# A change to a kernel

A Trainium2 kernel in Tile for eight cores. Each change is traced through the code before it is run; then its result is given, and at the end why.

## The inputs

From the reference program:

~~~python
kernel_name = 'mk_conv_attn_hybrid_d2_conv_nhwc1024_r4_ac42e3'
~~~

The reference program's inputs, by name, type and shape, before any split over the cores:

~~~text
x: bfloat16 [16, 16, 16, 256]
L0_conv_t: bfloat16 [16]
L0_conv_weights1: bfloat16 [16, 16, 16, 2]
L0_conv_ke_weights: bfloat16 [4, 8, 32]
L0_conv_ke_bias: bfloat16 [1, 1, 32]
L1_attn_W_q: bfloat16 [256, 256]
L1_attn_W_k: bfloat16 [256, 256]
L1_attn_W_v: bfloat16 [256, 256]
L1_attn_W_o: bfloat16 [256, 256]
L1_ffn_router_w: bfloat16 [256, 8]
L1_ffn_w_fc: bfloat16 [8, 256, 1024]
L1_ffn_w_proj: bfloat16 [8, 1024, 256]
~~~

## The kernel

This version passes the check below. Parts that the changes do not touch are left out, as marked.

~~~python
import math
import ml_dtypes
import numpy as np
import concourse.bass as bass
import concourse.tile as tile
from concourse import mybir
W = 96
F32 = mybir.dt.float32
BF16 = mybir.dt.bfloat16
ALU = mybir.AluOpType
AF = mybir.ActivationFunctionType
AX = mybir.AxisListType
NEG = -1.0e30
def input_shard_spec():
    return {"x": (("core_a", "core_b", "hbm"), None, None, None)}
def _consts():
    P = 128
    l = np.arange(256)
    m = np.arange(16)
    ang = 2 * np.pi * np.outer(l, m) / 256.0
    F = np.concatenate([np.cos(ang), -np.sin(ang)], axis=1)
    sc = np.where(m == 0, 1.0, 2.0) / 256.0
    Gr = (np.cos(ang) * sc).T
    Gi = (-np.sin(ang) * sc).T
    Gi[0] = 0.0
    G = np.concatenate([Gr, Gi], axis=0)
    q = np.arange(P)
# ... lines 28 to 38 stand in the diff
    gm = (q[:, None] // 8 == q[None, :] // 8) / 8.0
    half = 16
    fr = np.exp(np.float32(-math.log(10000.0)) * np.arange(half, dtype=np.float32) / np.float32(half)).astype(np.float32)
    ct = np.zeros((32, 3))
    ct[:, 0] = np.concatenate([fr, fr])
    ct[:, 1] = np.concatenate([np.zeros(16), np.full(16, 0.25)])
    ct[:, 2] = np.concatenate([np.zeros(16), np.full(16, np.pi / 2)])
    em = np.zeros((P, 16))
    k = np.arange(32)
# ... lines 48 to 54 stand in the diff
    P = 128
    can, cbn, cfn, ctn = _consts()
    ca_d = nc.inline_tensor(can, name="cst_a")
    cb_d = nc.inline_tensor(cbn, name="cst_b")
    cf_d = nc.inline_tensor(cfn, name="cst_f")
    ct_d = nc.inline_tensor(ctn, name="cst_t")
    out = outs[0]
    PE = mybir.EngineType.PE
    from contextlib import ExitStack, nullcontext
    with ExitStack() as st:
        cp = st.enter_context(tc.sbuf_pool(name="cp", bufs=1))
        wp = st.enter_context(tc.sbuf_pool(name="wp", bufs=1))
        sp = st.enter_context(tc.sbuf_pool(name="sp", bufs=2))
        ps = st.enter_context(tc.psum_pool(name="ps", bufs=2))
        pz = st.enter_context(tc.psum_pool(name="pz", bufs=1))
        def psum(tag, shape, dt, name):
            return (ps if tag in "abh" else pz).tile(shape, dt, name=name, tag=tag)
        x = []
        xv = ins["x"].rearrange("b t i c -> (b t i) c").rearrange("(n p) c -> p n c", p=P)
        def load(eng, shape, dt, src, name, pool=cp):
# ... lines 75 to 81 stand in the diff
        w8 = cp.tile([P, 16, 16, 2], BF16, name="w8")
        nc.sync.dma_start(out=w8[:].rearrange("p o x r -> p (o x r)"),
                          in_=ins["L0_conv_weights1"].rearrange("i o x r -> i (o x r)").partition_broadcast(8))
        cf = load(nc.sync, [P, cfn.shape[1]], F32, cf_d[:, :], "cf")
        keb = load(nc.sync, [32, 32], BF16, ins["L0_conv_ke_weights"].rearrange("h c m -> (h c) m"), "keb")
        kbb = load(nc.sync, [P, 32], BF16,
                   ins["L0_conv_ke_bias"].rearrange("a b m -> (a b m)").partition_broadcast(P), "kbb")
        Wqk = {}
        for nm in ("o", "q", "k", "v"):
# ... lines 91 to 115 stand in the diff
        WBA = cp.tile([P, 16, 4, 16], BF16, name="WBA")
        ab8 = cp.tile([P, 16, 16], BF16, name="ab8")
        awb = cp.tile([P, 2, 16], BF16, name="awb")
        rn = cp.tile([P, 16, 2], F32, name="rn")
        def timestep():
            v = nc.vector
            a_ = cp.tile([32, 16], F32, name="a_")
            u_ = cp.tile([32, 16], F32, name="u_")
            r_ = cp.tile([32, 16], F32, name="r_")
            v.tensor_scalar(a_[:], tb[:], freq, None, ALU.mult)
            yield
            v.tensor_scalar(u_[:], a_[:], 1.0 / (2 * math.pi), ph4, ALU.mult, ALU.add)
            yield
            MAGIC = 12582912.0
            v.tensor_scalar(u_[:], u_[:], MAGIC, None, ALU.add)
            yield
            v.tensor_scalar(u_[:], u_[:], MAGIC, None, ALU.subtract)
            yield
            C1 = 6.28125
            C2 = float(np.float32(np.round((2 * math.pi - C1) * 2**21) / 2**21))
            C3 = 2 * math.pi - C1 - C2
            src = a_
            for c in (C1, C2, C3):
                v.scalar_tensor_tensor(r_[:], u_[:], -c, src[:], ALU.mult, ALU.add)
                src = r_
                yield
            v.tensor_scalar(r_[:], r_[:], phs, 3.1415925, ALU.add, ALU.min)
            yield
            v.tensor_scalar(r_[:], r_[:], -3.1415925, None, ALU.max)
            nc.scalar.activation(E[:], r_[:], AF.Sin)
        kef = cp.tile([32, 32], F32, name="kef")
        def conv_weights():
# ... lines 148 to 154 stand in the diff
            return pt
        def conv_weights2(pt):
            nc.vector.tensor_tensor(wt[:].rearrange("p h x r -> p h (x r)"), pt[:],
                                    kbb[:].unsqueeze(1).to_broadcast([P, 2, 32]), ALU.add)
        w8r = w8[:].rearrange("p o x r -> p (x r) o")
        def expand(t):
            if t == 1:
                nc.scalar.activation(WBD[:, :, t, :], w8r, AF.Copy, scale=tm[:, t:t + 1])
            else:
                nc.vector.tensor_scalar(WBD[:, :, t, :], w8r, tm[:, t:t + 1], None, ALU.mult)
        a8 = cp.tile([P, 16, 16], F32, name="a8")
        sq8 = cp.tile([P, 16, 16, 2], F32, name="sq8")
        def abs_weights():
            nc.scalar.activation(sq8[:], w8[:], AF.Square)
        def abs_weights2():
            nc.gpsimd.tensor_tensor(a8[:], sq8[:, :, :, 0], sq8[:, :, :, 1], ALU.add)
        def expand_abs():
            for t in range(4):
                nc.vector.tensor_scalar(WBA[:, :, t, :], ab8[:], tm[:, t:t + 1], None, ALU.mult)
        def conv_norm():
            sq = cp.tile([P, 2, 16, 2], F32, name="sq")
            nc.vector.tensor_tensor(sq[:], wt[:], wt[:], ALU.mult)
            aw = cp.tile([P, 2, 16], F32, name="aw")
            nc.vector.tensor_tensor(aw[:], sq[:, :, :, 0], sq[:, :, :, 1], ALU.add)
# ... lines 179 to 185 stand in the diff
                    nc.tensor.matmul(pn[r, xx, :], WBA[r, xx].rearrange("p t o -> p (t o)"), awb[r, :, xx],
                                     start=True, stop=True)
            nc.vector.tensor_scalar(rn[:], pn[:], 1e-12, 1.0, ALU.add, ALU.max)
            nc.vector.reciprocal(rn[:], rn[:])
        WoT = cp.tile([P, 2, 256], BF16, name="WoT")
        A = cp.tile([P, 2, 256], BF16, name="A")
# ... lines 192 to 201 stand in the diff
        def router_b(pR):
            for k in range(2):
                nc.vector.scalar_tensor_tensor(Rc[:, k, :], pR[:], -1.0 / 256, Rf[:, k, :], ALU.mult, ALU.add)
# ... lines 205 to 236 stand in the diff
                    for ek in range(2):
                        nc.tensor.matmul(pBR[:, dk, :], Wqk["v"][:, ek, dk * 128:(dk + 1) * 128], WRhl[:, h, ek, :],
                                         start=(i == 0), stop=(i == 3))
                        i += 1
            nc.vector.tensor_copy(B[:, :, 256:264], pBR[:])
        def weight_products0():
            pw = psum("h", [P, 2, 256], BF16, "pw")
            for ek in range(2):
                for dk in range(2):
                    nc.tensor.transpose(pw[:, dk, ek * 128:(ek + 1) * 128], Wqk["o"][:, ek, dk * 128:(dk + 1) * 128], ident)
            nc.scalar.copy(WoT[:], pw[:])
        def weight_products1():
            pA = psum("h", [P, 2, 256], F32, "pA")
            for dk in range(2):
                for ek in range(2):
                    nc.tensor.matmul(pA[:, dk, :], Wqk["q"][:, ek, dk * 128:(dk + 1) * 128], Wqk["k"][:, ek, :],
                                     start=(ek == 0), stop=(ek == 1))
            nc.scalar.activation(A[:], pA[:], AF.Copy, scale=1.0 / 16)
        def weight_products2():
            pB = psum("h", [P, 2, 256], F32, "pB")
            for dk in range(2):
                for ek in range(2):
# ... lines 259 to 377 stand in the diff
            bs = sp.tile([P, 2, 6], F32, name="bs2")
            for n in range(2):
                nc.vector.bn_stats(bs[:, n, :], src[n])
            for n in range(2):
# ... lines 382 to 388 stand in the diff
            nc.vector.scalar_tensor_tensor(nmr[:], mv[:, 1, 0:1], -1.0, rs[:, 1:2], ALU.mult, ALU.mult)
            nc.vector.tensor_scalar(dst[:, 0, :], src[0], mv[:, 0, 0:1], rs[:, 0:1], ALU.subtract, ALU.mult)
            nc.scalar.activation(dst[:, 1, :], src[1], AF.Identity, bias=nmr[:], scale=rs[:, 1:2])
        T2s, lgs, Ms = {}, {}, {}
# ... lines 393 to 399 stand in the diff
            xn = cp.tile([P, 2, 256], BF16, name=f"xn{b}")
            rs1 = cp.tile([P, 2], F32, name=f"rs1{b}")
            src = [t[:] for t in pc]
            mv = ln_stats(src, rs1, f"1{b}")
            yield
            ln_apply(src, xn, mv, rs1, f"1{b}")
            T1 = cp.tile([P, 2, 256], F32, name=f"T1{b}")
            for n in range(2):
# ... lines 408 to 414 stand in the diff
                for k in range(2):
# ... lines 416 to 423 stand in the diff
            for dk in range(2):
                for k in range(2):
                    nc.tensor.matmul(pu[dk][:], A[:, k, dk * 128:(dk + 1) * 128], xnT[:, k, :],
                                     start=(k == 0), stop=(k == 1))
            nc.scalar.copy(uT[:, 0, :], pu[0][:])
            nc.vector.tensor_copy(uT[:, 1, :], pu[1][:])
            yield
            def values(n):
                pv = psum(tg, [P, 264], F32, "pv")
                for k in range(2):
# ... lines 434 to 441 stand in the diff
                for k in range(2):
                    nc.tensor.matmul(pS[qt][:, :kv], uT[:, k, qt * 128:(qt + 1) * 128],
                                     xnT[:, k, :kv], start=False, stop=(k == 1))
            values(1)
            yield
            T2 = cp.tile([P, 2, 256], F32, name=f"T2{b}")
            lg = cp.tile([P, 2, 8], F32, name=f"lg{b}")
            nmx, pr, sm, rsm, prT, pO = {}, {}, {}, {}, {}, {}
            for qt in (1, 0):
                kv = 128 * (qt + 1)
                nmx[qt] = sp.tile([P, 1], F32, name="nmx")
                nc.vector.tensor_reduce(nmx[qt][:], pS[qt][:, :kv], AX.X, ALU.max, negate=True)
                pr[qt] = sp.tile([P, 256], BF16, name="pr")
                sm[qt] = sp.tile([P, 1], F32, name="sm")
                exps[b] = nc.scalar.activation(pr[qt][:, :kv], pS[qt][:, :kv], AF.Exp, bias=nmx[qt][:],
                                               accum_out=sm[qt][:])
            yield
            for qt in (1, 0):
                kv = 128 * (qt + 1)
                rsm[qt] = sp.tile([P, 1], F32, name="rsm")
                nc.vector.reciprocal(rsm[qt][:], sm[qt][:])
                pT = psum(tg, [P, 256], BF16, "pT")
                for kt in range(qt + 1):
                    nc.tensor.transpose(pT[:, kt * 128:(kt + 1) * 128], pr[qt][:, kt * 128:(kt + 1) * 128], ident)
                prT[qt] = sp.tile([P, 256], BF16, name="prT")
# ... lines 467 to 477 stand in the diff
        exps, tls, Cs, wss = {}, {}, {}, {}
        def route_stage(b):
            tg = "ab"[b]
            T2, lg = T2s[b], lgs[b]
            top = cp.tile([P, 2, 8], F32, name=f"top{b}")
            tix = cp.tile([P, 2, 8], mybir.dt.uint32, name=f"tix{b}")
            for n in (1, 0):
                nc.vector.max(top[:, n, :], lg[:, n, :])
            xn2 = cp.tile([P, 2, 256], BF16, name=f"xn2{b}")
            rs2 = cp.tile([P, 2], F32, name=f"rs2{b}")
            src = [T2[:, 0, :], T2[:, 1, :]]
            mv = ln_stats(src, rs2, f"2{b}")
            for n in (1, 0):
                nc.vector.max_index(tix[:, n, :], top[:, n, :], lg[:, n, :])
            OH = cp.tile([P, 2, 2, 8], F32, name=f"OH{b}")
            nc.vector.tensor_tensor(OH[:], e8.unsqueeze(1).unsqueeze(1).to_broadcast([P, 2, 2, 8]),
                                    tix[:, :, 0:2].unsqueeze(3).to_broadcast([P, 2, 2, 8]), ALU.is_equal)
            M = cp.tile([P, 2, 8], BF16, name=f"M{b}")
            nc.vector.tensor_tensor(M[:], OH[:, :, 0, :], OH[:, :, 1, :], ALU.add)
            pp = psum(tg, [P, 2, 8], F32, "pp")
            nc.tensor.matmul(pp[:].rearrange("p a b -> p (a b)"), tri, M[:].rearrange("p a b -> p (a b)"),
                             start=True, stop=False, skip_group_check=True)
            nc.tensor.matmul(pp[:, 1, :], ones, M[:, 0, :], start=False, stop=True, skip_group_check=True)
            P1 = cp.tile([P, 2, 8], F32, name=f"P1{b}")
            nc.vector.scalar_tensor_tensor(P1[:], pp[:], 1.0, M[:], ALU.add, ALU.mult)
            Pm = cp.tile([P, 2, 8, W], BF16, name=f"Pm{b}")
            def onehot(e0, e1):
                for n in range(2):
                    nc.vector.tensor_tensor(Pm[:, n, e0:e1], iota1.unsqueeze(1).to_broadcast([P, e1 - e0, W]),
                                            P1[:, n, e0:e1].unsqueeze(2).to_broadcast([P, e1 - e0, W]), ALU.is_equal)
            onehot(0, 2)
            ln_apply(src, xn2, mv, rs2, f"2{b}")
            Ms[b] = (xn2, Pm)
            yield
            dl = cp.tile([P, 2], F32, name=f"dl{b}")
            nc.vector.tensor_tensor(dl[:], top[:, :, 0], top[:, :, 1], ALU.subtract)
            nc.vector.tensor_tensor(dl[:], dl[:], rs2[:], ALU.mult)
            th = cp.tile([P, 2], F32, name=f"th{b}")
            nc.scalar.activation(th[:], dl[:], AF.Tanh, scale=0.5)
            cw = cp.tile([P, 2, 2], F32, name=f"cw{b}")
            nc.vector.tensor_scalar(cw[:, :, 0], th[:], 0.5, 0.5, ALU.mult, ALU.add)
            nc.vector.tensor_scalar(cw[:, :, 1], th[:], -0.5, 0.5, ALU.mult, ALU.add)
            nc.vector.tensor_tensor(OH[:], OH[:], cw[:].unsqueeze(3).to_broadcast([P, 2, 2, 8]), ALU.mult)
            Cb = cp.tile([P, 2, 8], BF16, name=f"C{b}")
            nc.vector.tensor_tensor(Cb[:], OH[:, :, 0, :], OH[:, :, 1, :], ALU.add)
            for e in range(2, 8, 2):
                onehot(e, e + 2)
            Cs[b] = Cb
        def slot_weights(b):
            xn2, Pm = Ms[b]
            pws = psum("g", [W, 8], F32, "pws")
            for e in range(8):
                for n in range(2):
                    nc.tensor.matmul(pws[:, e:e + 1], Pm[:, n, e, :], Cs[b][:, n, e:e + 1], start=(n == 0), stop=(n == 1))
            ws = cp.tile([W, 8], F32, name=f"ws{b}")
            nc.vector.tensor_copy(ws[:], pws[:])
            wss[b] = ws
        xes, PTs, hTs, yTs, accs = {}, {}, {}, {}, {}
        def gather(s):
            b, e = divmod(s, 8)
            xn2, Pm = Ms[b]
            pg = psum("g", [P, 2, 2 * W], F32, "pgt")
            for k in range(2):
                for n in range(2):
                    nc.tensor.matmul(pg[:, k, :], xn2[:, n, k * 128:(k + 1) * 128],
                                     Pm[:, n, e:e + 2, :].rearrange("p e w -> p (e w)"), start=(n == 0), stop=(n == 1))
            xe = sp.tile([P, 2, 2 * W], BF16, name="xe")
            nc.vector.tensor_copy(xe[:], pg[:])
            for i in range(2):
                xes[s + i] = xe[:, :, i * W:(i + 1) * W]
        def weights_t(s):
            b, e = divmod(s, 8)
            Pm = Ms[b][1]
            ptr = psum("ab"[s // 8], [W, 2, 2, 128], BF16, "ptr")
            for i in range(2):
                for n in range(2):
                    nc.tensor.transpose(ptr[:, i, n, :], Pm[:, n, e + i, :], ident)
            PT = sp.tile([W, 2, 2, 128], BF16, name="PT")
# ... lines 556 to 558 left out
        def fc(s, hb):
            e = s % 8
            if hb == 0:
                hTs[s] = sp.tile([P, 8, W], BF16, name="hT")
            ph = psum("h", [P, 4, W], F32, "ph")
            for f4 in range(4):
                f = hb * 4 + f4
                for k in range(2):
                    nc.tensor.matmul(ph[:, f4, :], wfc[e][:, k, f * 128:(f + 1) * 128], xes[s][:, k, :],
                                     start=(k == 0), stop=(k == 1))
            with nullcontext():
                nc.scalar.activation(hTs[s][:, hb * 4:hb * 4 + 4, :], ph[:], AF.Gelu)
        def proj(s):
            e = s % 8
            py = psum("a", [P, 2, W], F32, "py")
            for dd in range(2):
                for f in range(8):
                    nc.tensor.matmul(py[:, dd, :], wpj[e][:, f, dd * 128:(dd + 1) * 128], hTs[s][:, f, :],
                                     start=(f == 0), stop=(f == 7))
            yT = sp.tile([P, 2, W], BF16, name="yT")
            nc.vector.tensor_copy(yT[:], py[:])
            yTs[s] = yT
        def proj_direct(s):
            e = s % 8
            py = psum("a", [W, 256], F32, "pyd")
            for f in range(8):
                nc.tensor.matmul(py[:], hTs[s][:, f, :], wpj[e][:, f, :], start=(f == 0), stop=(f == 7))
            y = sp.tile([W, 256], BF16, name="y")
            nc.vector.tensor_scalar(y[:], py[:], wss[s // 8][:, e:e + 1], None, ALU.mult)
            yTs[s] = y
        def yback(s):
            pyt = psum("ab"[s // 8], [W, 256], BF16, "pyt")
            for dd in range(2):
                nc.tensor.transpose(pyt[:, dd * 128:(dd + 1) * 128], yTs[s][:, dd, :], ident)
            y = sp.tile([W, 256], BF16, name="y")
            nc.vector.tensor_scalar(y[:], pyt[:], wss[s // 8][:, s % 8:s % 8 + 1], None, ALU.mult)
            yTs[s] = y
        def scatter(s):
            b, e = divmod(s, 8)
            if e == 0:
                accs[b] = psum("acc", [P, 2, 256], F32, "acc")
            acc = accs[b]
            for n in range(2):
                nc.tensor.matmul(acc[:, n, :], PTs[s][:, n, :], yTs[s][:], start=(e == 0 and n == 0), stop=(e == 7),
                                 skip_group_check=True)
        def send(b):
            acc, T2 = accs[b], T2s[b]
            mine = cp.tile([P, 2, 256], BF16, name=f"mine{b}")
            for n in range(2):
                nc.vector.tensor_tensor(mine[:, n, :], acc[:, n, :], T2[:, n, :], ALU.add)
            ev = cp.tile([P, 8, 2, 256], BF16, name=f"every{b}")
            with tc.collective(replica_groups=[list(range(8))], shared_outs=[ev[:]], sems=1) as cc:
                (recv,) = cc.sems
                cc.remote_dma_broadcast_einops(ev[:], mine[:], remote_sem=recv, repeat="R p n f -> S p R n f")
                cc.wait_inc(recv, 16, acquire=[ev[:]])
            of = out.rearrange("b t i c -> (b t i) c").rearrange("(r b n p) c -> b p r n c", r=8, b=2, p=P)
            for r in range(8):
                (nc.sync if r % 2 == 0 else nc.scalar).dma_start(out=of[b][:, r], in_=ev[:, r])
        def step(s):
            if s < 16:
                fc(s, 0)
                fc(s, 1)
            if s % 2 == 1 and s + 1 < 16:
                gather(s + 1)
            if 2 <= s < 18:
                if s - 2 < 15:
                    yback(s - 2)
            if s % 2 == 0 and s < 16:
                weights_t(s)
            if 1 <= s < 17:
                (proj if s - 1 < 15 else proj_direct)(s - 1)
            if 2 <= s < 18:
                scatter(s - 2)
        V_, S_, G_ = mybir.EngineType.DVE, mybir.EngineType.Activation, mybir.EngineType.Pool
        with tc.manual_schedule(engines={PE, V_, S_, G_}):
# ... lines 634 to 646 stand in the diff
            nc.gpsimd.tensor_copy(kef[:], keb[:])
            nc.gpsimd.tensor_copy(Rf[:], Rb[:])
            nc.scalar.preload_act_table(AF.Sqrt)
            pt = [None]
# ... lines 651 to 709 stand in the diff
        with tc.manual_schedule(engines={PE}):
            for s in range(10):
                if s == 7:
                    slot_weights(1)
                step(s)
        send(0)
        with tc.manual_schedule(engines={PE}):
            for s in range(10, 18):
                step(s)
        send(1)
~~~

## The check

Each version is built for the chip and then run in the instruction-level simulator with its race detector on. The run must end, and the outputs must be finite and agree with the reference within bounds. A version can fail by a data race, a semaphore race, a deadlock, NaN or inf, wrong values, a read of memory that it has not written, or a refusal by the build. The simulator fills memory that was never written with NaN and refuses most reads of bytes that still belong to an earlier tile. Tile gives a tile its slot at its first write; tiles of one tag take their slots in the order in which the code first writes them, while other ready work may be reordered; a deadlock over slots is found when the kernel is built.

## Change 1, to the kernel above

~~~diff
--- before.py
+++ after.py
@@ -28,11 +28,12 @@
     cmask = np.concatenate([np.zeros((P, P)), np.where(q[None, :] <= q[:, None], 0.0, NEG)], axis=1)
     tri = (q[:, None] < q[None, :]).astype(np.float64)
     Fp = F.reshape(2, P, 32).transpose(1, 0, 2).reshape(P, 64)
-    Gz = np.zeros((P, 2, 256))
-    for n in range(2):
-        Gz[32 * n:32 * n + 32, n] = G
-    GT = Gz[:64].reshape(64, 2, 2, P).transpose(3, 2, 1, 0).reshape(P, 256)
-    Gz = Gz.reshape(P, 512)
+    Gz = np.zeros((P, 4, 256))
+    for g in range(4):
+        Gz[32 * g:32 * g + 32, g] = G
+    GT = np.tile(G.reshape(32, 2, P).transpose(2, 1, 0), (1, 1, 4)).reshape(P, 256)
+    gb = (q[:, None] // 32 == np.arange(4)[None, :])
+    Gz = Gz.reshape(P, 1024)
     io = np.tile(np.arange(1, W + 1)[None, :], (P, 1))
     ca = np.concatenate([np.eye(P), Fp], axis=1).astype(ml_dtypes.bfloat16)
     cb = np.concatenate([Gz, cmask, tri, np.ones((P, P)), GT, io], axis=1).astype(ml_dtypes.bfloat16)
@@ -48,7 +49,7 @@
     em[:32] = (k[:, None] // 8 == np.arange(16)[None, :] % 4)
     tm = ((q[:, None] // 16) % 4 == np.arange(4)[None, :])
     e8 = np.tile(np.arange(8)[None, :], (P, 1))
-    cf = np.concatenate([gm, em, tm, e8], axis=1).astype(np.float32)
+    cf = np.concatenate([gm, em, tm, e8, gb], axis=1).astype(np.float32)
     return ca, cb, cf, ct.astype(np.float32)
 def kernel(tc, ins, outs):
     nc = tc.nc
@@ -75,7 +76,8 @@
             t = pool.tile(shape, dt, name=name)
             eng.dma_start(out=t[:], in_=src)
             return t
-        x.append(load(nc.sync, [P, 2, 256], BF16, xv[:, 0:2, :], "x0"))
+        xa = load(nc.sync, [P, 2, 2, 256], BF16, xv.rearrange("p (b n) c -> p b n c", b=2), "xa")
+        x = [xa[:, 0], xa[:, 1]]
         ca = load(nc.sync, [P, can.shape[1]], BF16, ca_d[:, :], "ca")
         tb = load(nc.sync, [32, 16], BF16, ins["L0_conv_t"][:].partition_broadcast(32), "tb")
         ct = load(nc.sync, [32, 3], F32, ct_d[:, :], "ct")
@@ -91,25 +93,25 @@
             Wqk[nm] = load(nc.gpsimd, [P, 2, 256], BF16, ins["L1_attn_W_" + nm].rearrange("(k p) d -> p k d", p=P), "W" + nm)
         Rb = load(nc.sync, [P, 2, 8], BF16, ins["L1_ffn_router_w"].rearrange("(k p) e -> p k e", p=P), "Rb")
         cb = load(nc.sync, [P, cbn.shape[1]], BF16, cb_d[:, :], "cb")
-        x.append(load(nc.sync, [P, 2, 256], BF16, xv[:, 2:4, :], "x1"))
         wfc, wpj = [], []
         for e in range(8):
             wfc.append(load(nc.sync, [P, 2, 1024], BF16, ins["L1_ffn_w_fc"][e].rearrange("(k p) f -> p k f", p=P), f"wfc{e}", wp))
             wpj.append(load(nc.sync, [P, 8, 256], BF16, ins["L1_ffn_w_proj"][e].rearrange("(k p) d -> p k d", p=P), f"wpj{e}", wp))
         ident = ca[:, 0:128]
         Fm = ca[:, 128:192].rearrange("p (k m) -> p k m", k=2)
-        Gz = cb[0:64, 0:512].rearrange("p (n l) -> p n l", n=2)
-        cmask = cb[:, 512:768]
-        tri = cb[:, 768:896]
-        ones = cb[:, 896:1024]
-        GT = cb[:, 1024:1280].rearrange("p (k n m) -> p k n m", k=2, n=2)
-        iota1 = cb[:, 1280:1280 + W]
+        Gz = cb[:, 0:1024].rearrange("p (g l) -> p g l", g=4)
+        cmask = cb[:, 1024:1280]
+        tri = cb[:, 1280:1408]
+        ones = cb[:, 1408:1536]
+        GT = cb[:, 1536:1792].rearrange("p (k m) -> p k m", k=2)
+        iota1 = cb[:, 1792:1792 + W]
         gm = cf[:, 0:128]
         em = cf[0:32, 128:144]
         tm = cf[:, 144:148]
         e8 = cf[:, 148:156]
+        gb = cf[:, 156:160]
         freq, ph4, phs = ct[:, 0:1], ct[:, 1:2], ct[:, 2:3]
-        mh = cp.tile([P, 2], F32, name="mh")
+        mh = cp.tile([P, 4], F32, name="mh")
         E = cp.tile([32, 16], F32, name="E")
         wt = cp.tile([P, 2, 16, 2], F32, name="wt")
         WBD = cp.tile([P, 32, 4, 16], BF16, name="WBD")
@@ -148,7 +150,7 @@
             Em = cp.tile([32, 16, 16], F32, name="Em")
             nc.vector.tensor_tensor(Em[:], E[:].unsqueeze(2).to_broadcast([32, 16, 16]),
                                     em.unsqueeze(1).to_broadcast([32, 16, 16]), ALU.mult)
-            pt = psum("g", [P, 2, 32], F32, "pt")
+            pt = psum("acc", [P, 2, 32], F32, "pt")
             for h in range(2):
                 nc.tensor.matmul(pt[:, h, :], Em[:].rearrange("k t i -> k (t i)")[:, h * 128:(h + 1) * 128], kef[:],
                                  start=True, stop=True)
@@ -179,7 +181,7 @@
             nc.scalar.activation(awb[:], aw[:], AF.Sqrt)
             nc.scalar.preload_act_table(AF.Exp)
         def conv_norm2():
-            pn = psum("g", [P, 16, 2], F32, "pn")
+            pn = psum("acc", [P, 16, 2], F32, "pn")
             for xx in range(16):
                 for g in range(2):
                     r = slice(64 * g, 64 * g + 64)
@@ -192,10 +194,10 @@
         B = cp.tile([P, 2, 264], BF16, name="B")
         Rc = cp.tile([P, 2, 8], F32, name="Rc")
         Rhl = cp.tile([P, 2, 16], BF16, name="Rhl")
-        GRhl = cp.tile([64, 2, 16], BF16, name="GRhl")
+        GRhl = cp.tile([P, 4, 16], BF16, name="GRhl")
         Rf = cp.tile([P, 2, 8], F32, name="Rf")
         def router_a():
-            pR = psum("g", [P, 8], F32, "pR")
+            pR = psum("acc", [P, 8], F32, "pR")
             for k in range(2):
                 nc.tensor.matmul(pR[:], ones, Rb[:, k, :], start=(k == 0), stop=(k == 1))
             return pR
@@ -205,32 +207,33 @@
             nc.vector.tensor_copy(Rhl[:, :, 0:8], Rc[:])
             nc.vector.tensor_tensor(Rhl[:, :, 8:16], Rc[:], Rhl[:, :, 0:8], ALU.subtract)
         def router_c():
-            pGR = psum("g", [64, 2, 8], F32, "pGR")
-            for n in range(2):
-                i = 0
-                for h in range(2):
-                    for k in range(2):
-                        nc.tensor.matmul(pGR[:, n, :], GT[:, k, n, :], Rhl[:, k, 8 * h:8 * h + 8],
-                                         start=(i == 0), stop=(i == 3))
-                        i += 1
-            pWR = psum("acc", [P, 2, 16], F32, "pWR")
+            pGR = psum("acc", [P, 8], F32, "pGR")
+            i = 0
+            for h in range(2):
+                for k in range(2):
+                    nc.tensor.matmul(pGR[:], GT[:, k, :], Rhl[:, k, 8 * h:8 * h + 8], start=(i == 0), stop=(i == 3))
+                    i += 1
+            pWR = psum("b", [P, 2, 16], F32, "pWR")
             for ek in range(2):
                 for dk in range(2):
                     nc.tensor.matmul(pWR[:, ek, :], Wqk["o"][:, dk, ek * 128:(ek + 1) * 128], Rhl[:, dk, :],
                                      start=(dk == 0), stop=(dk == 1))
             return pGR, pWR
         WR = cp.tile([P, 2, 8], F32, name="WR")
+        GR = cp.tile([P, 4, 8], F32, name="GR")
         wrh = cp.tile([P, 2, 8], F32, name="wrh")
         WRhl = cp.tile([P, 2, 2, 8], BF16, name="WRhl")
         def router_d(pGR, pWR):
             nc.vector.tensor_copy(wrh[:], pWR[:, :, 0:8])
-            nc.vector.tensor_copy(GRhl[:, :, 0:8], pGR[:])
+            gbb = gb.unsqueeze(2).to_broadcast([P, 4, 8])
+            nc.vector.tensor_tensor(GR[:], pGR[:].unsqueeze(1).to_broadcast([P, 4, 8]), gbb, ALU.mult)
             nc.vector.tensor_tensor(WR[:], pWR[:, :, 8:16], wrh[:], ALU.add)
-            nc.vector.tensor_tensor(GRhl[:, :, 8:16], pGR[:], GRhl[:, :, 0:8], ALU.subtract)
+            nc.vector.tensor_copy(GRhl[:, :, 0:8], GR[:])
+            nc.vector.tensor_tensor(GRhl[:, :, 8:16], GR[:], GRhl[:, :, 0:8], ALU.subtract)
             nc.vector.tensor_copy(WRhl[:, 0], WR[:])
             nc.vector.tensor_tensor(WRhl[:, 1], WR[:], WRhl[:, 0], ALU.subtract)
         def router_e():
-            pBR = psum("g", [P, 2, 8], F32, "pBR")
+            pBR = psum("acc", [P, 2, 8], F32, "pBR")
             for dk in range(2):
                 i = 0
                 for h in range(2):
@@ -259,119 +262,127 @@
                     nc.tensor.matmul(pB[:, dk, :], Wqk["v"][:, ek, dk * 128:(dk + 1) * 128], WoT[:, ek, :],
                                      start=(ek == 0), stop=(ek == 1))
             nc.scalar.copy(B[:, :, 0:256], pB[:])
-        T1s, TLs = {}, {}
-        def conv_px(b):
-            px = psum("ab"[b], [P, 2, 256], BF16, "px")
-            for k in range(2):
-                for n in range(2):
-                    nc.tensor.transpose(px[:, k, n * 128:(n + 1) * 128], x[b][:, n, k * 128:(k + 1) * 128], ident)
-            return px
-        def conv_front(b, px, fill=lambda: None):
-            tg = "ab"[b]
-            xT = cp.tile([P, 2, 256], BF16, name=f"xT{b}")
-            gst = cp.tile([P, 2, 2], F32, name=f"gst{b}")
-            bs = sp.tile([P, 2, 6], F32, name="bs")
-            for k in range(2):
-                nc.vector.bn_stats(bs[:, k, :], px[:, k, :])
-            nc.scalar.copy(xT[:], px[:])
+        xT = cp.tile([P, 2, 2, 256], BF16, name="xT")
+        def conv_px():
+            pxs = []
+            for b in range(2):
+                px = psum("ab"[b], [P, 2, 256], BF16, "px")
+                for k in range(2):
+                    for n in range(2):
+                        nc.tensor.transpose(px[:, k, n * 128:(n + 1) * 128], x[b][:, n, k * 128:(k + 1) * 128], ident)
+                pxs.append(px)
+            return pxs
+        def conv_front(pxs, fill):
+            gst = cp.tile([P, 2, 2, 2], F32, name="gst")
+            bs = cp.tile([P, 2, 2, 6], F32, name="bs")
+            for b in range(2):
+                for k in range(2):
+                    nc.vector.bn_stats(bs[:, b, k, :], pxs[b][:, k, :])
+                nc.scalar.copy(xT[:, b], pxs[b][:])
+            for b in range(2):
+                for k in range(2):
+                    nc.vector.bn_aggr(gst[:, b, k, :], bs[:, b, k, :])
+                    fill()
+            gs4 = gst[:].rearrange("p b k s -> p (b k) s")
+            g2 = cp.tile([P, 4], F32, name="g2")
+            nc.vector.tensor_tensor(g2[:], gs4[:, :, 0], gs4[:, :, 0], ALU.mult)
             fill()
-            for k in range(2):
-                nc.vector.bn_aggr(gst[:, k, :], bs[:, k, :])
-                fill()
-            g2 = cp.tile([P, 2], F32, name=f"g2{b}")
-            nc.vector.tensor_tensor(g2[:], gst[:, :, 0], gst[:, :, 0], ALU.mult)
-            fill()
-            nc.vector.tensor_tensor(gst[:, :, 1], gst[:, :, 1], g2[:], ALU.add)
+            nc.vector.tensor_tensor(gs4[:, :, 1], gs4[:, :, 1], g2[:], ALU.add)
             for _ in range(5):
                 fill()
-            return xT, gst
-        def conv_pg(b, gst):
-            pg = psum("ab"[b], [P, 2, 2], F32, "pg")
-            nc.tensor.matmul(pg[:].rearrange("p a b -> p (a b)"), gm, gst[:].rearrange("p a b -> p (a b)"),
+            return gs4
+        def conv_pg(gs4):
+            pg = psum("g", [P, 4, 2], F32, "pg")
+            nc.tensor.matmul(pg[:].rearrange("p a b -> p (a b)"), gm, gs4.rearrange("p a b -> p (a b)"),
                              start=True, stop=True)
             return pg
-        def conv_front2(b, pg, fill=lambda: None):
-            gs = cp.tile([P, 2, 2], F32, name=f"gs{b}")
+        def conv_front2(pg, fill):
+            gs = cp.tile([P, 4, 2], F32, name="gs")
             nc.vector.tensor_copy(gs[:], pg[:])
-            gv = cp.tile([P, 2], F32, name=f"gv{b}")
+            gv = cp.tile([P, 4], F32, name="gv")
             nc.vector.tensor_tensor(gv[:], gs[:, :, 0], gs[:, :, 0], ALU.mult)
             nc.vector.scalar_tensor_tensor(gv[:], gs[:, :, 1], 1e-5, gv[:], ALU.add, ALU.subtract)
-            grs = cp.tile([P, 2], F32, name=f"grs{b}")
+            grs = cp.tile([P, 4], F32, name="grs")
             nc.gpsimd.tensor_tensor(grs[:], gv[:], mh[:], ALU.pow)
-            nm = cp.tile([P, 2, 2], BF16, name=f"nm{b}")
+            nm = cp.tile([P, 2, 4], BF16, name="nm")
             nc.vector.tensor_scalar(nm[:, 0, :], gs[:, :, 0], -1.0, None, ALU.mult)
             nc.vector.scalar_tensor_tensor(nm[:, 1, :], gs[:, :, 0], -1.0, nm[:, 0, :], ALU.mult, ALU.subtract)
             fill()
-            Fs = cp.tile([P, 2, 32], BF16, name=f"Fs{b}")
-            for k in range(2):
-                nc.vector.tensor_scalar(Fs[:, k, :], Fm[:, k, :], grs[:, k:k + 1], None, ALU.mult)
+            Fs = cp.tile([P, 2, 2, 32], BF16, name="Fs")
+            for b in range(2):
+                nc.vector.tensor_tensor(Fs[:, b], Fm, grs[:, 2 * b:2 * b + 2].unsqueeze(2).to_broadcast([P, 2, 32]),
+                                        ALU.mult)
             return nm, Fs
-        def conv_mid(b, xT, nm, Fs):
-            tg = "ab"[b]
-            pf = psum(tg, [P, 2, 2, 16], F32, "pf")
-            first = True
-            for j in range(2):
-                for k in range(2):
-                    nc.tensor.matmul(pf[:].rearrange("p n r x -> p n (r x)"), nm[:, j, k:k + 1].to_broadcast([P, P]),
-                                     Fs[:, k, :].unsqueeze(1).to_broadcast([P, 2, 32]), start=first, stop=False,
-                                     skip_group_check=True)
-                    first = False
-            for n in range(2):
-                for k in range(2):
-                    nc.tensor.matmul(pf[:, n].rearrange("p r x -> p (r x)"), xT[:, k, n * 128:(n + 1) * 128], Fs[:, k, :],
-                                     start=False, stop=(k == 1), skip_group_check=True)
+        def conv_mid(nm, Fs):
+            pf = psum("g", [P, 2, 2, 2, 16], F32, "pf")
+            for b in range(2):
+                first = True
+                for j in range(2):
+                    for k in range(2):
+                        nc.tensor.matmul(pf[:, b].rearrange("p n r x -> p n (r x)"),
+                                         nm[:, j, 2 * b + k:2 * b + k + 1].to_broadcast([P, P]),
+                                         Fs[:, b, k, :].unsqueeze(1).to_broadcast([P, 2, 32]),
+                                         start=(first and b == 0), stop=False, skip_group_check=True)
+                        first = False
+                for n in range(2):
+                    for k in range(2):
+                        nc.tensor.matmul(pf[:, b, n].rearrange("p r x -> p (r x)"), xT[:, b, k, n * 128:(n + 1) * 128],
+                                         Fs[:, b, k, :], start=False, stop=(k == 1), skip_group_check=True)
             return pf
-        def conv_mid2(b, pf):
-            tg = "ab"[b]
-            Z = cp.tile([P, 16, 6], BF16, name=f"Z{b}")
-            t1 = cp.tile([P, 2, 2, 16], F32, name=f"t1{b}")
-            t2 = cp.tile([P, 2, 2, 16], F32, name=f"t2{b}")
+        Z = cp.tile([P, 16, 3, 2, 2], BF16, name="Z")
+        def conv_mid2(pf):
+            t1 = cp.tile([P, 2, 2, 2, 16], F32, name="t1")
+            t2 = cp.tile([P, 2, 2, 2, 16], F32, name="t2")
             wre = wt[:, :, :, 0].unsqueeze(2).to_broadcast([P, 2, 2, 16])
             wim = wt[:, :, :, 1].unsqueeze(2).to_broadcast([P, 2, 2, 16])
-            nc.vector.tensor_tensor(t1[:], pf[:], wre, ALU.mult)
-            nc.vector.tensor_tensor(t2[:], pf[:], wim, ALU.mult)
-            zv = Z[:].rearrange("p x q -> p q x")
-            nc.vector.tensor_tensor(zv[:, 2:4, :], t1[:, :, 0, :], t2[:, :, 1, :], ALU.subtract)
-            nc.vector.tensor_tensor(zv[:, 4:6, :], t1[:, :, 1, :], t2[:, :, 0, :], ALU.add)
-            nc.vector.scalar_tensor_tensor(zv[:, 0:2, :], t1[:, :, 1, :], -1.0, t2[:, :, 0, :], ALU.mult, ALU.subtract)
-            return Z
-        def conv_mix(b, Z, po, x0, x1):
-            for xx in range(x0, x1):
+            for b in range(2):
+                nc.vector.tensor_tensor(t1[:, b], pf[:, b], wre, ALU.mult)
+                nc.vector.tensor_tensor(t2[:, b], pf[:, b], wim, ALU.mult)
+            zv = Z[:].rearrange("p x c b h -> p c b h x")
+            nc.vector.tensor_tensor(zv[:, 1], t1[:, :, :, 0, :], t2[:, :, :, 1, :], ALU.subtract)
+            nc.vector.tensor_tensor(zv[:, 2], t1[:, :, :, 1, :], t2[:, :, :, 0, :], ALU.add)
+            nc.vector.scalar_tensor_tensor(zv[:, 0], t1[:, :, :, 1, :], -1.0, t2[:, :, :, 0, :], ALU.mult, ALU.subtract)
+        def conv_mix(po):
+            for xx in range(16):
                 for ri in range(2):
                     for g in range(2):
                         r = slice(64 * g, 64 * g + 64)
-                        nc.tensor.matmul(po[r, xx, :], WBD[r, 2 * xx + ri].rearrange("p t o -> p (t o)"),
-                                         Z[r, xx, 2 - 2 * ri:6 - 2 * ri], start=(ri == 0), stop=(ri == 1))
-        def conv_back(b, xT, po):
-            tg = "ab"[b]
-            xb = x[b]
-            OF = cp.tile([P, 2, 2, 16], BF16, name=f"OF{b}")
-            nc.vector.tensor_tensor(OF[:], po[:].rearrange("p x (r h) -> p h r x", r=2),
-                                    rn[:].rearrange("p x h -> p h x").unsqueeze(2).to_broadcast([P, 2, 2, 16]), ALU.mult)
-            yield
-            pot = psum(tg, [64, 128], BF16, "pot")
-            nc.tensor.transpose(pot[:], OF[:].rearrange("p h r x -> p (h r x)"), ident)
-            OFT = cp.tile([64, 128], BF16, name=f"OFT{b}")
+                        nc.tensor.matmul(po[r, xx], WBD[r, 2 * xx + ri].rearrange("p t o -> p (t o)"),
+                                         Z[r, xx, 1 - ri:3 - ri].rearrange("p c b h -> p (c b h)"),
+                                         start=(ri == 0), stop=(ri == 1))
+        def conv_back(po):
+            OF = cp.tile([P, 2, 2, 2, 16], BF16, name="OF")
+            pov = po[:].rearrange("p x (r b h) -> p b h r x", r=2, b=2)
+            rnb = rn[:].rearrange("p x h -> p h x").unsqueeze(2).to_broadcast([P, 2, 2, 16])
+            for b in range(2):
+                nc.vector.tensor_tensor(OF[:, b], pov[:, b], rnb, ALU.mult)
+            yield
+            pot = psum("g", [P, P], BF16, "pot")
+            nc.tensor.transpose(pot[:], OF[:].rearrange("p b h r x -> p (b h r x)"), ident)
+            OFT = cp.tile([P, P], BF16, name="OFT")
             nc.vector.tensor_copy(OFT[:], pot[:])
-            pc = [psum("ah"[n] if b == 0 else tg, [P, 256], F32, "pc") for n in range(2)]
-            for n in range(2):
-                nc.tensor.matmul(pc[n][:], ident, xb[:, n, :], start=True, stop=False)
-            yield
-            for n in range(2):
-                nc.tensor.matmul(pc[n][:], OFT[:], Gz[:, n, :], start=False, stop=True)
+            pc = {}
+            for b in range(2):
+                pc[b] = [psum("ab"[b], [P, 256], F32, "pc") for n in range(2)]
+                for n in range(2):
+                    nc.tensor.matmul(pc[b][n][:], ident, x[b][:, n, :], start=True, stop=False)
+            yield
+            for b in range(2):
+                for n in range(2):
+                    nc.tensor.matmul(pc[b][n][:], OFT[:], Gz[:, 2 * b + n, :], start=False, stop=True)
             yield pc, OFT
-        def token_logits(b, xT, OFT):
-            tl = psum("acc" if b == 0 else "b", [P, 2, 8], F32, "tlp")
-            for n in range(2):
+        def token_logits(OFT):
+            tl = psum("g", [P, 4, 8], F32, "tlp")
+            for g in range(4):
+                b, n = divmod(g, 2)
                 for k in range(2):
                     for h in range(2):
-                        nc.tensor.matmul(tl[:, n, :], xT[:, k, n * 128:(n + 1) * 128], Rhl[:, k, 8 * h:8 * h + 8],
+                        nc.tensor.matmul(tl[:, g, :], xT[:, b, k, n * 128:(n + 1) * 128], Rhl[:, k, 8 * h:8 * h + 8],
                                          start=(k == 0 and h == 0), stop=False)
                 for h in range(2):
-                    nc.tensor.matmul(tl[:, n, :], OFT[:], GRhl[:, n, 8 * h:8 * h + 8],
-                                     start=False, stop=(h == 1))
-            t = cp.tile([P, 2, 8], F32, name=f"tl{b}")
-            nc.scalar.copy(t[:], tl[:])
+                    nc.tensor.matmul(tl[:, g, :], OFT[:], GRhl[:, g, 8 * h:8 * h + 8], start=False, stop=(h == 1))
+            t = cp.tile([P, 2, 2, 8], F32, name="tl")
+            nc.scalar.copy(t[:].rearrange("p b n e -> p (b n) e"), tl[:])
             return t
         def ln_stats(src, rs_out, nm):
             mv = cp.tile([P, 2, 2], F32, name="mv" + nm)
@@ -382,7 +393,7 @@
                 nc.vector.bn_aggr(mv[:, n, :], bs[:, n, :])
             ve = cp.tile([P, 2], F32, name="ve" + nm)
             nc.vector.tensor_scalar(ve[:], mv[:, :, 1], 1e-5, None, ALU.add)
-            nc.gpsimd.tensor_tensor(rs_out[:], ve[:], mh[:], ALU.pow)
+            nc.gpsimd.tensor_tensor(rs_out[:], ve[:], mh[:, 0:2], ALU.pow)
             return mv
         def ln_apply(src, dst, mv, rs, nm):
             nmr = cp.tile([P, 1], F32, name="nmr" + nm)
@@ -393,7 +404,7 @@
         def mask(b, pS):
             for qt in (1, 0):
                 kv = 128 * (qt + 1)
-                pS[qt] = psum("hb"[b], [P, 256], F32, "pS")
+                pS[qt] = psum("h" if b == 0 else ("acc", "g")[qt], [P, 256], F32, "pS")
                 nc.tensor.matmul(pS[qt][:, :kv], ident, cmask[:, 256 - kv:256], start=True, stop=False)
         def attn_stage(b, pc, tl):
             tg = "ab"[b]
@@ -408,7 +419,7 @@
                 nc.scalar.copy(T1[:, n, :], pc[n][:])
             xnT = cp.tile([P, 2, 256], BF16, name=f"xnT{b}")
             yield
-            pxt = psum(tg, [P, 2, 256], BF16, "pxt")
+            pxt = psum("h", [P, 2, 256], BF16, "pxt")
             for n in range(2):
                 if n:
                     yield
@@ -416,8 +427,7 @@
                     nc.tensor.transpose(pxt[:, k, n * 128:(n + 1) * 128], xn[:, n, k * 128:(k + 1) * 128], ident)
             nc.vector.tensor_copy(xnT[:], pxt[:])
             pS, V = {}, cp.tile([P, 2, 264], BF16, name=f"V{b}")
-            if b == 0:
-                mask(b, pS)
+            mask(b, pS)
             yield
             uT = cp.tile([P, 2, 256], BF16, name=f"uT{b}")
             pu = [psum(tg, [P, 256], F32, "pu") for _ in range(2)]
@@ -434,8 +444,6 @@
                     nc.tensor.matmul(pv[:], xnT[:, k, n * 128:(n + 1) * 128], B[:, k, :],
                                      start=(k == 0), stop=(k == 1))
                 nc.scalar.copy(V[:, n, :], pv[:])
-            if b:
-                mask(b, pS)
             values(0)
             for qt in (1, 0):
                 kv = 128 * (qt + 1)
@@ -467,11 +475,11 @@
                 nc.vector.tensor_copy(prT[qt][:, :kv], pT[:, :kv])
             yield
             for qt in (1, 0):
-                pO[qt] = psum("h" if b == 0 else tg, [P, 264], F32, "pO")
+                pO[qt] = psum("h" if b == 0 else ("acc", "g")[qt], [P, 264], F32, "pO")
                 for kt in range(qt + 1):
                     nc.tensor.matmul(pO[qt][:], prT[qt][:, kt * 128:(kt + 1) * 128], V[:, kt, :],
                                      start=(kt == 0), stop=(kt == qt))
-                nc.vector.scalar_tensor_tensor(lg[:, qt, :], pO[qt][:, 256:264], rsm[qt][:], tls[b][:, qt, :], ALU.mult, ALU.add)
+                nc.vector.scalar_tensor_tensor(lg[:, qt, :], pO[qt][:, 256:264], rsm[qt][:], tls[0][:, b, qt, :], ALU.mult, ALU.add)
                 nc.vector.scalar_tensor_tensor(T2[:, qt, :], pO[qt][:, 0:256], rsm[qt][:], T1[:, qt, :], ALU.mult, ALU.add)
             T2s[b], lgs[b] = T2, lg
             yield
@@ -634,13 +642,12 @@
             nc.gpsimd.memset(mh[:], -0.5)
             nc.scalar.preload_act_table(AF.Sin)
             ts = timestep()
-            res = []
-            px0 = conv_px(0)
-            xT0, gst0 = conv_front(0, px0, lambda: next(ts, None))
+            pxs = conv_px()
+            gs4 = conv_front(pxs, lambda: next(ts, None))
             for _ in ts:
                 pass
             expand(1)
-            pg0 = conv_pg(0, gst0)
+            pg = conv_pg(gs4)
             weight_products0()
             abs_weights()
             weight_products1()
@@ -651,59 +658,45 @@
             def fill():
                 expand(0)
                 pt[0] = conv_weights()
-            nm0, Fs0 = conv_front2(0, pg0, fill)
+                expand(2)
+            nm, Fs = conv_front2(pg, fill)
             abs_weights2()
-            expand(2)
             expand(3)
-            pf0 = conv_mid(0, xT0, nm0, Fs0)
+            pf = conv_mid(nm, Fs)
             conv_weights2(pt[0])
             pR = router_a()
-            px1 = conv_px(1)
-            Z0 = conv_mid2(0, pf0)
+            conv_mid2(pf)
             nc.scalar.activation(ab8[:].rearrange("p x o -> p o x"), a8[:], AF.Sqrt)
             conv_norm()
-            po0 = psum("a", [P, 16, 4], F32, "po")
-            conv_mix(0, Z0, po0, 0, 16)
+            po = psum("a", [P, 16, 8], F32, "po")
+            conv_mix(po)
             expand_abs()
             router_b(pR)
-            xT1, gst1 = conv_front(1, px1)
             conv_norm2()
-            cb0 = conv_back(0, xT0, po0)
-            next(cb0)
+            cbk = conv_back(po)
+            next(cbk)
             pGR, pWR = router_c()
-            next(cb0)
-            pc0, OFT0 = next(cb0)
+            next(cbk)
+            pc, OFT = next(cbk)
             router_d(pGR, pWR)
-            at0 = attn_stage(0, pc0, None)
-            next(at0)
-            pg1 = conv_pg(1, gst1)
+            at = [attn_stage(b, pc[b], None) for b in range(2)]
+            next(at[0])
+            weight_products2()
             router_e()
-            weight_products2()
-            nm1, Fs1 = conv_front2(1, pg1, lambda: next(at0))
-            tls[0] = token_logits(0, xT0, OFT0)
-            next(at0)
-            pf1 = conv_mid(1, xT1, nm1, Fs1)
-            next(at0)
-            Z1 = conv_mid2(1, pf1)
-            next(at0)
-            po1 = psum("b", [P, 16, 4], F32, "po")
-            next(at0)
-            conv_mix(1, Z1, po1, 0, 10)
-            next(at0)
-            conv_mix(1, Z1, po1, 10, 16)
-            next(at0)
-            cb1 = conv_back(1, xT1, po1)
-            next(cb1)
-            next(at0)
-        next(cb1)
-        pc1, OFT1 = next(cb1)
+            next(at[1])
+            next(at[0])
+            tls[0] = token_logits(OFT)
+            while True:
+                for b in range(2):
+                    if next(at[b], at) is at:
+                        at[b] = None
+                if at[0] is None and at[1] is None:
+                    break
+                at = [a or iter(()) for a in at]
         ro0 = route_stage(0)
         next(ro0)
         gather(0)
         next(ro0, None)
-        tls[1] = token_logits(1, xT1, OFT1)
-        for _ in attn_stage(1, pc1, None):
-            pass
         slot_weights(0)
         for _ in route_stage(1):
             pass
~~~

### Trace

1. The hunks, in order.
   - Constants: `Gz` grows to four 32-row groups, `GT` is tiled four times, and `gb` joins `cf`.
   - Load: `xa` replaces `x0` and `x1`. The `cb` slices are renumbered, and `mh` becomes [P,4].
   - `pt`, `pn`, `pR`, `pGR` and `pBR` move to tag `acc`, and `pWR` moves to `b`. `GRhl` becomes [P,4,16], with a new `GR`.
   - The conv stages handle both batches: `pg`, `pf`, `pot` and `tlp` on `g`, `po` on `a`, `pc` on `a`/`b`.
   - Attention: `pS` is on `h` for b=0 and `acc`/`g` for b=1. `pxt` is on `h` for both. `pO` follows the tags of `pS`. `mask` now runs after the xnT copy for both batches, and `tls[0][:, b, qt, :]` is read.
   - Driver: one conv pass, then two `attn_stage` generators stepped alternately inside the manual schedule.

2. Constant slices. `cb` holds 1024+256+128+128+256+96 columns: Gz 0:1024, cmask 1024:1280, tri 1280:1408, ones 1408:1536, GT 1536:1792, iota1 from 1792. All agree. `cf` is 128+16+4+8+4, so `gb` at 156:160 agrees. `mh` is [P,4], and `ln_stats` reads `mh[:, 0:2]`. These indices close.

3. Conv arithmetic. Is the column order kept through the mix? `Z` is [x, c, b, h] with c = (-im, re, im). `Z[r, xx, 1 - ri:3 - ri]` gives (re, im) for ri=0 and (-im, re) for ri=1. The eight output columns are (r b h), and `pov` unpacks exactly that. `OF` flattens to b*64 + h*32 + r*16 + x, so batch b, half n occupies rows 32*(2b+n). `Gz[:, 2 * b + n, :]` is nonzero only in those rows. `GR` masks with `gb` the same way, so the values agree.

4. Accumulation in `pf`. Only `start=(first and b == 0)` clears the bank. Batch 1's first matmul writes other columns of that bank, with their bits still clear, so it overwrites them. The Trainium skill's PSUM page gives this idiom: one first_mm per bank and quadrant, later groups on disjoint columns. Nothing is lost. In `tlp` each g group finishes before the next one starts, which is also sound.

5. PSUM capacity. `ps` has bufs=2 with tags a, b, h, which makes 6 banks. `pz` has bufs=1 with g and acc, which makes 2. `tag in "abh"` is false for "acc" and "g". The total is 8 banks, and the largest tiles (`pA`, `pB`, `acc`, [P,2,256] F32) are exactly 2 KiB.

6. Single-slot tags before the loop.
   - `acc`: pt, pR, pn, pGR, pBR. pt is read by `conv_weights2` before `router_a`. pR is read by `router_b` before `conv_norm2`. pn is read inside `conv_norm2`. pGR is read by `router_d` before `router_e`.
   - `g`: pg, pf, pot, tlp. Each is read by `gs`, by `conv_mid2`, and by the OFT copy before its successor is written.
   
   Both close.

7. Tags `a` and `b` in `conv_back`. `a` runs px0, po, pc00, pc01; px0 and po have been read by then. `b` runs px1, pWR, pc10, pc11. Does pc11 wait on something stuck behind it? pWR is released by `router_d`, written in the code after pc11's first matmul, but `router_d` runs on the Vector engine. It needs only the pGR and pWR matmuls, which precede pc11 on the PE. Ahead of it on the Vector queue is the OFT copy, which needs only the `pot` transpose, also earlier on the PE. The PE waits and the Vector engine proceeds, so there is no cycle.

8. Generator positions. The yields of `attn_stage` are:
   - y1 after `ln_stats`;
   - y2 after `ln_apply` and T1;
   - y3 between the n=0 and n=1 transposes of `pxt`;
   - y4 after the xnT copy and `mask`;
   - y5 after uT;
   - y6 after values and scores;
   - y7 after the exps;
   - later ones for pT and pO.
   
   Before the loop, at[0] is advanced twice (to y2) and at[1] once (to y1).
   - Trip 1: at[0] writes pxt0 with n=0, to y3; at[1] runs `ln_apply`, to y2.
   - Trip 2: at[0] does n=1, copies xnT and runs `mask(0, pS)`, to y4; at[1] then executes `pxt = psum("h", [P, 2, 256], BF16, "pxt")` and its n=0 transposes, to y3.
   - Trip 3: at[0] does pu, to y5; at[1] finishes pxt1 and runs `mask(1, pS)`, to y4.
   - Trip 4: at[0] does values and scores, to y6.
   - Trip 5: at[0] runs the reductions and exps, to y7.

9. Tag `h`, two slots, in first-write order: pw to slot 0, pA to slot 1, pB to slot 0 (pw read by the WoT copy), pxt0 to slot 1 (pA read by the A activation). Then `mask(0)`: pS0[1] takes slot 0 after `nc.scalar.copy(B[:, :, 0:256], pB[:])`. pS0[0] takes slot 1 after `nc.vector.tensor_copy(xnT[:], pxt[:])`. Both slots now hold batch 0 scores, because `pS[qt] = psum("h" if b == 0 else ("acc", "g")[qt], ...)` gives h for both qt.

10. The next `h` tile is pxt1, first written in trip 2. Which slot can it get? pS0[1] or pS0[0] must first be released. Their last readers are the `tensor_reduce` and the `AF.Exp` activation of trip 5. Those need the matmuls `xnT[:, k, :kv], start=False, stop=(k == 1)` of trip 4, which run on the PE and also write pS0. The PE order is the code order, since the loop stands inside `with tc.manual_schedule(engines={PE, V_, S_, G_})`. So pxt1's transpose waits for a slot whose release needs PE matmuls queued behind that transpose. Could some other engine break the wait, as in step 7? No: the blocked instruction and the needed ones are both on the PE. This is a cycle.

11. Could the count of trips be off by one? at[1] would have to stay behind y2 until trip 5 for the cycle to vanish. It starts at y1 and advances once per trip, so it asks for pxt1 in trip 2. If it had been two steps further along, pxt1 would have come before mask(0), but the printed driver does not do that. The count stands.

12. Remaining places. `next(at[b], at) is at` compares against the current list, `None` entries become empty iterators, and the loop ends. `pS` for b=1 on acc and g would wait for pBR and tlp, both read before the loop. The new Vector operands read at most one PSUM tensor each, and `grs` and `GR` are written before they are read. The SBUF total cannot be formed, and the growth is small. No earlier fault appears.

13. Weighing: the h-slot cycle depends on no timing, because two slots hold pS0[1] and pS0[0] while pxt1 is ahead of the score matmuls in a fixed PE order. The values and the other tags close. The forecast is a deadlock over slots, found when the kernel is built.

Verdict before the run: it deadlocks (chance of passing: 4 in 100).

### Result

The version deadlocked.

~~~text
concourse.bass_interp.DeadlockException: Deadlock detected!
Tile pxt_549 (needed by I-550, InstMatmult from kernel.py::427) is waiting for a slot of tag 'h' of pool 'ps' (bufs=2); all of that tag's slots are held by pS_545, pS_547.
If the tiles on a line above must be live at the same time, raise bufs= for their tag or give some of them another tag.
Core 0, ins I-551, InstMatmult from kernel.py::427 deadlocked waiting for instruction I-550, InstMatmult from kernel.py::427 to start in instruction I-551
Core 0, ins I-555, InstMatmult from kernel.py::436 deadlocked waiting for instruction I-551, InstMatmult from kernel.py::427 to start in instruction I-555
Core 0, ins I-556, InstMatmult from kernel.py::436 deadlocked waiting for instruction I-555, InstMatmult from kernel.py::436 to start in instruction I-556
Core 0, ins I-557, InstMatmult from kernel.py::436 deadlocked waiting for instruction I-556, InstMatmult from kernel.py::436 to start in instruction I-557
Core 0, ins I-559, InstTensorCopy from kernel.py::438 deadlocked waiting for instruction I-556, InstMatmult from kernel.py::436 to complete in instruction I-559
Core 0, ins I-560, InstTensorCopy from kernel.py::439 deadlocked waiting for instruction I-558, InstMatmult from kernel.py::436 to complete in instruction I-560
Core 0, ins I-560, InstTensorCopy from kernel.py::439 deadlocked waiting for instruction I-555, InstMatmult from concourse/ker
~~~

## Trying a fix

Steps 9 and 10 found this: `pxt_549` is batch 1's `pxt`, and `pS_545` and `pS_547` are batch 0's scores holding both `h` slots. The change moved `pxt` from `tg` to `h`; returning that line to `tg` keeps both batches interleaved.

~~~diff
--- before.py
+++ after.py
@@ -420,5 +420,5 @@
             xnT = cp.tile([P, 2, 256], BF16, name=f"xnT{b}")
             yield
-            pxt = psum("h", [P, 2, 256], BF16, "pxt")
+            pxt = psum(tg, [P, 2, 256], BF16, "pxt")
             for n in range(2):
                 if n:
~~~

`pxt` now takes its batch's `pc[0]` slot, whose last readers are issued by y2. `pu` takes the `pc[1]` slot and the one freed by the xnT copy. Up to the end of the loop, tag `h` then runs pw, pA, pB, both pS, both pO, each freed earlier. Bank totals stay at 8. The shared two-slot `pr`, `sm`, `rsm` and `prT` tiles of batch 0 are read before batch 1 rewrites them. A hidden second fault is the remaining risk. Chance of passing: 87 in 100.

The patched version passed the check.

The pass confirms that `pxt` on `tg` removes the slot cycle; the patched version was not run on a chip. The patch cures the fault for the check and adds no order that the data did not need, except that `pxt` now waits for its batch's `pc` tile to be read. It restores one line and keeps the rest of the change. Starting batch 1's stage two trips later is another place, untested.

## Why change 1 failed

The rule comes from the code and the message: in a fixed PE order, a PE write may wait for a slot only if that slot's last readers need no PE instruction behind the write.

Before the change, batch 1 took `pxt` on its own tag `b`, and its stage ran after batch 0's. In the patched version, the `pc` tile that gives up its slot is last read by the T1 copy, which needs only earlier PE work.

On a chip. The build stops while the instructions are being ordered, so no program exists and nothing reaches a chip.

The trace in hindsight. Steps 8 to 10 decided it: the generator trips, the two `h` slots taken by the score tiles, and the fixed PE order.

Step 11 is false where it says that at[1] would have to stay behind y2 until trip 5. at[0] is stepped first in each trip, so a pxt1 first written in trip 4 would already stand behind batch 0's score matmuls in the PE order. Its slot would then wait only for the reduction and the exp, which run on other engines. The step's count of trips for the printed driver is right.

The result leaves the arithmetic of steps 2 to 4 to the patched version, which kept those lines and met the check. The fault could be found without the left-out lines.

To carry over. When two stage generators are interleaved under a manual PE order, list the first writes of each PSUM tag across both. For each write that needs a used slot, check that the slot's last reader depends on no PE instruction later in that order.
